# A change to a kernel

A Trainium2 kernel in raw Bass. Each change is traced through the code before it is run; then its result is given, and at the end why.

## The inputs

The reference program's inputs, by name, type and shape:

~~~text
x: float32 [12500, 32]
src: int32 [200000]
dst: int32 [200000]
edge_attr3_2x32: float32 [200000, 2, 32]
edge_attr_4: float32 [200000, 4]
edge_attr_8: float32 [200000, 8]
L0_gnn_W1: float32 [32, 32]
L0_gnn_b1: float32 [32]
L0_gnn_W2s: float32 [32, 64]
L0_gnn_b2s: float32 [64]
L0_gnn_W2d: float32 [32, 64]
L0_gnn_b2d: float32 [64]
L0_gnn_attn: float32 [1, 2, 32]
L2_gnn_W1: float32 [8, 64]
L2_gnn_b1: float32 [64]
L2_gnn_W2: float32 [64, 64]
L2_gnn_b2: float32 [64]
L2_gnn_W3: float32 [64, 256]
L2_gnn_b3: float32 [256]
L2_gnn_Ws: float32 [8, 8]
L2_gnn_Wv: float32 [8, 8]
L3_gnn_w: float32 [4, 32, 32]
L3_gnn_fc_w: float32 [1, 64]
L3_gnn_fc_b: float32 [1]
L3_gnn_bias: float32 [32]
~~~

## The kernel

This version passes the check below. Parts that the changes do not touch are left out, as marked.

~~~python
import concourse.bass as bass
from concourse import mybir
from contextlib import ExitStack
F32 = mybir.dt.float32
I32 = mybir.dt.int32
BF16 = mybir.dt.bfloat16
ALU = mybir.AluOpType
# ... lines 8 to 15 stand in the diff
NP = 128
NB = -(-NODES // NP)
TAIL = NODES - (NB - 1) * NP
NPAD = NB * NP
GR = 4
GROUPS = CH // GR
BIG = 1.0e30
HEADS0, HEADS3 = 2, 4
ATT = HEADS3 * FEAT
ATT_SUMS = ATT + HEADS3
ATT_ROW = ATT_SUMS + HEADS3
class Chain:
    def __init__(self, eng, sem):
        self.eng, self.sem, self.n = eng, sem, 0
    def link(self, ins):
        self.n += 1
        return ins.then_inc(self.sem, 1)
    def mark(self, ins):
        self.link(ins)
        return self.n
    def until(self, n):
        self.eng.wait_ge(self.sem, n)
    def join(self):
        self.eng.wait_ge(self.sem, self.n)
    def step(self, ins):
        self.link(ins)
        self.join()
    def restart(self):
        if self.n:
            self.join()
            self.eng.sem_clear(self.sem)
            self.n = 0
class Kernel:
    def __init__(self, nc, stack):
        self.nc, self.stack, self.sems, self.used, self.owned = nc, stack, {}, [], 0
    def sem(self, name):
        if name not in self.sems:
            self.sems[name] = self.stack.enter_context(self.nc.semaphore(name))
        if name not in self.used:
            self.used.append(name)
        return self.sems[name]
    def own(self, name):
        self.owned += 1
        return self.stack.enter_context(self.nc.semaphore(f"{name}_{self.owned}"))
    def recycle(self):
        names, self.used = self.used, []
        with self.nc.Block() as block:
            @block.sync
            def _(sp):
                for name in names:
                    sp.sem_clear(self.sems[name])
    def wait(self, eng, who, sem, value):
        if isinstance(value, int):
            if value > 0:
                eng.wait_ge(sem, value)
            return
        eng.wait_ge(sem, value)
        eng.sem_inc(self.sem("tick_" + who), 1)
def pairs(eng, body, first=0, end=PAIRS, ahead=False):
    if first == 0:
        body(0)
        first = 1
    with eng.Fori(first, end - ahead) as i:
        body(i)
    if ahead:
        body(end - 1)
def known_ge(t, n):
    return isinstance(t, int) and t >= n
def first_chunk(t):
    return isinstance(t, int) and t == 0
def first_pair(t):
    return isinstance(t, int) and t < 2
def cols(t):
    return bass.ds(t * CH, CH)
def build(nc, A, out):
    top = ExitStack()
    with top:
        K = Kernel(nc, top)
        names = {}
        def once(name):
            names[name] = names.get(name, 0) + 1
            return name if names[name] == 1 else f"{name}_{names[name]}"
        def sb(stack, name, shape, dt=F32):
            return stack.enter_context(nc.sbuf_tensor(once(name), shape, dt))
        def ps(stack, name, shape, dt=F32):
            return stack.enter_context(nc.psum_tensor(once(name), shape, dt))
        def dram(name, shape, dt=F32):
            return nc.dram_tensor(name, shape, dt, kind="Internal").ap()
        x = sb(top, "x", [NP, NB, FEAT])
        h = sb(top, "h", [NP, NB, FEAT])
        ident = sb(top, "ident", [128, 128])
        identb = sb(top, "identb", [128, 128], BF16)
        ones = sb(top, "ones", [128, 128])
        before = sb(top, "before", [128, 128])
        iota_row = sb(top, "iota_row", [128, 128], BF16)
# ... lines 111 to 117 stand in the diff
        has_dst = sb(top, "has_dst", [NP, NB])
        first_dst = sb(top, "first_dst", [NP, NB], I32)
        first_src = sb(top, "first_src", [NP, NB], I32)
        last_src = sb(top, "last_src", [NP, NB], I32)
        has_src = sb(top, "has_src", [NP, NB])
        base_src = sb(top, "base_src", [NP, NB])
        tab_s0 = dram("tab_s0", (NPAD, 64))
        tab_d0 = dram("tab_d0", (NPAD, 64))
        tab_h = dram("tab_h", (NPAD, FEAT))
        tab_h3 = dram("tab_h3", (NPAD, FEAT + HEADS3))
        tab_a3 = dram("tab_a3", (NPAD, HEADS3))
        en_rows = dram("en_rows", (EDGES, 64))
        ev_rows = dram("ev_rows", (EDGES + NPAD, 64))
        own_rows = dram("own_rows", (EDGES + NPAD, HEADS3))
        sums = dram("sums", (EDGES, FEAT))
        sums3 = dram("sums3", (EDGES, ATT_ROW))
        by_src = dram("by_src", (EDGES, 2), I32)
        def edge_rows(ap):
            if len(ap.shape) == 1:
                return ap.rearrange("(p c) -> p c", p=EP)
            if len(ap.shape) == 2:
                return ap.rearrange("(p c) f -> p c f", p=EP)
            return ap.rearrange("(p c) h f -> p c h f", p=EP)
        def node_rows(ap):
            return ap.rearrange("(b l) f -> l b f", l=NP)
        with ExitStack() as st:
            iota_i = sb(st, "iota_i", [128, 128], I32)
            pbase_i = sb(st, "pbase_i", [128, 1], I32)
            node_i = sb(st, "node_i", [NP, NB], I32)
            loaded, made, iotas = K.sem("loaded"), K.sem("made"), K.sem("iotas")
            chain_v, chain_p = K.sem("chain_v"), K.sem("chain_p")
            zeroed = K.sem("zeroed")
            block = st.enter_context(nc.Block())
            @block.sync
            def _(sp):
                sp.dma_start(src_i[:, :], edge_rows(A["src"])).then_inc(loaded, 16)
                sp.dma_start(dst_i[:, :], edge_rows(A["dst"])).then_inc(loaded, 16)
                full = (NB - 1) * NP
                sp.dma_start(x[:, 0:NB - 1, :], A["x"][0:full, :].rearrange("(b l) f -> l b f", l=NP)).then_inc(loaded, 16)
                sp.wait_ge(zeroed, 1)
                sp.dma_start(x[0:TAIL, NB - 1, :], A["x"][full:NODES, :]).then_inc(loaded, 16)
                sp.wait_ge(loaded, 64)
            @block.gpsimd
            def _(pool):
                c = Chain(pool, chain_p)
                nc.gpsimd.iota(iota_i[:, :], [[1, 128]], base=0, channel_multiplier=0).then_inc(iotas, 1)
                nc.gpsimd.iota(pbase_i[:, :], [[0, 1]], base=0, channel_multiplier=COLS).then_inc(iotas, 1)
                nc.gpsimd.iota(node_i[:, :], [[NP, NB]], base=0, channel_multiplier=1).then_inc(iotas, 1)
                c.link(nc.gpsimd.memset(ident[:, :], 0.0))
                c.step(nc.gpsimd.memset(before[:, :], 0.0))
                nc.gpsimd.affine_select(out=ident[:, :], in_=ident[:, :], compare_op=ALU.not_equal, fill=1.0,
                                        base=0, pattern=[[-1, 128]], channel_multiplier=1).then_inc(made, 1)
                nc.gpsimd.affine_select(out=before[:, :], in_=before[:, :], compare_op=ALU.is_ge, fill=1.0,
                                        base=0, pattern=[[-1, 128]], channel_multiplier=1).then_inc(made, 1)
                c.restart()
            @block.vector
            def _(dve):
                nc.vector.memset(zeros[:, :], 0.0)
                nc.vector.memset(x[:, NB - 1, :], 0.0).then_inc(zeroed, 1)
                nc.vector.memset(zbias[:, :], 0.0)
                nc.vector.memset(ones[:, :], 1.0)
                dve.wait_ge(iotas, 3)
                nc.vector.tensor_copy(node_of[:, :], node_i[:, :])
                nc.vector.tensor_copy(iota_row[:, :], iota_i[:, :])
                nc.vector.tensor_copy(pbase[:, :], pbase_i[:, :])
                dve.wait_ge(made, 2)
                nc.vector.tensor_copy(identb[:, :], ident[:, :])
        K.recycle()
        class EdgeMasks:
            def __init__(self, name, first_keys, last_keys):
                self.first_keys, self.last_keys = first_keys, last_keys
                self.cont = sb(top, "cont_" + name, [EP, COLS])
                self.endrow = sb(top, "endrow_" + name, [EP, 1], I32)
                self.fwd_row = sb(top, "fwd_row_" + name, [128, EP])
                self.fwd_all = sb(top, "fwd_all_" + name, [128, EP])
            def scratch(self, st, ends=None):
                self.ends = ends
                self.first_seg = ends.first_seg if ends else sb(st, "first_seg", [EP, COLS])
                self.key = sb(st, "key", [EP, COLS])
                self.nxt_i = sb(st, "nxt_i", [EP, 1], I32)
# ... lines 198 to 488 left out
        class Spread:
            def __init__(self, st, width, table, masks):
                self.masks = masks
                self.width, self.whole, self.table = width, table, edge_rows(table[0:EDGES, :])
# ... lines 493 to 553 left out
                @block.scalar
                def _(act):
                    act.wait_ge(shifted, 1)
                    nc.scalar.activation(e[:, :, :], e[:, :, :], ACT.Exp).then_inc(exped, 1)
                @block.vector
                def _(dve):
                    c = Chain(dve, chain_v)
                    def totals(r, flags, op0, op1):
                        for j in range(n_heads):
                            c.link(nc.vector.tensor_tensor_scan(run[:, j, :], flags[:, 0:COLS], e[:, j, :], -BIG if op1 == ALU.max else 0.0, op0, op1))
                        c.join()
                        for j in range(n_heads):
                            c.link(nc.vector.tensor_tensor_scan(tot[:, j, ::-1], flags[:, 1:COLS + 1][:, ::-1], run[:, j, ::-1], -BIG if op1 == ALU.max else 0.0, op0, ALU.max))
                        c.join()
                        dve.sem_inc(tot_done, 1)
                        dve.wait_ge(turned, r + 1)
                        comb = ALU.add if op1 == ALU.max else ALU.mult
                        c.link(nc.vector.tensor_tensor(edge_t[:, 0, :], turn[:, 0, 0:EP], flags_t[:, 0, :], comb))
                        c.link(nc.vector.tensor_tensor(edge_t[:, 1, :], turn[:, 1, 0:EP], flags_t[:, 1, :], comb))
                        none = -BIG if op1 == ALU.max else 0.0
                        c.link(nc.vector.memset(carry_t[:, 0, 0:1], none))
                        c.step(nc.vector.memset(carry_t[:, 1, EP:EP + 1], none))
                        c.link(nc.vector.tensor_tensor_scan(carry_t[:, 0, 1:EP + 1], flags_t[:, 2, :], edge_t[:, 0, :], none, comb, op1))
                        c.step(nc.vector.tensor_tensor_scan(carry_t[:, 1, 0:EP][:, ::-1], flags_t[:, 3, ::-1], edge_t[:, 1, ::-1], none, comb, op1))
                        dve.sem_inc(scanned, 1)
                        dve.wait_ge(backed, r + 1)
                        c.step(nc.vector.tensor_copy(carry[:, :, :], back[:, :, 0:n_heads]))
                        for side, member in enumerate((neg_first, neg_last) if op1 == ALU.max else (dst_ends.first_seg, dst_ends.last_seg)):
                            for j in range(n_heads):
                                c.link(nc.vector.scalar_tensor_tensor(tot[:, j, :], member[:, :], carry[:, side, j:j + 1], tot[:, j, :], comb, op1))
                            c.join()
                    flag_rows = (by_dst.fwd_row, dst_ends.bwd_row, by_dst.fwd_all, dst_ends.bwd_all)
                    for src_mask, dst_mask in ((by_dst.cont, neg_cont), (dst_ends.first_seg, neg_first), (dst_ends.last_seg, neg_last)):
                        c.link(nc.vector.tensor_scalar(dst_mask[:, 0:COLS], src_mask[:, :], BIG, -BIG, ALU.mult, ALU.add))
                    c.link(nc.vector.tensor_copy(same[:, 0:COLS], by_dst.cont[:, :]))
                    c.link(nc.vector.memset(neg_cont[:, COLS:], -BIG))
                    c.link(nc.vector.memset(same[:, COLS:], 0.0))
                    for n, row in enumerate(flag_rows):
                        c.link(nc.vector.tensor_scalar(flags_t[:, n, :], row[0:n_heads, :], BIG, -BIG, ALU.mult, ALU.add))
                    c.join()
                    totals(0, neg_cont, ALU.add, ALU.max)
                    nc.vector.tensor_tensor(e[:, :, :], e[:, :, :], tot[:, :, :], ALU.subtract).then_inc(shifted, 1)
                    for n, row in enumerate(flag_rows):
                        c.link(nc.vector.tensor_copy(flags_t[:, n, :], row[0:n_heads, :]))
                    c.join()
                    dve.wait_ge(exped, 1)
                    totals(1, same, ALU.mult, ALU.add)
                    c.step(nc.vector.tensor_scalar(tot[:, :, :], tot[:, :, :], floor, None, ALU.max))
                    c.step(nc.vector.reciprocal(run[:, :, :], tot[:, :, :]))
                    c.step(nc.vector.tensor_tensor(e[:, :, :], e[:, :, :], run[:, :, :], ALU.mult))
                    c.restart()
            K.recycle()
        def load(pairs_):
            loaded = K.sem("loaded")
            with nc.Block() as block:
                @block.sync
                def _(sp):
                    for target, source in pairs_:
                        sp.dma_start(target, source, allow_slow_non_contiguous=True).then_inc(loaded, 16)
                    sp.wait_ge(loaded, 16 * len(pairs_))
            K.recycle()
        def on_all(ap, n=NP):
            return ap.unsqueeze(0).to_broadcast([n, ap.shape[0]])
        ends_stack = ExitStack()
        dst_ends = SegmentEnds(ends_stack)
        e0 = ExitStack()
        alpha = sb(e0, "alpha", [EP, HEADS0, COLS])
        lo_s = sb(e0, "lo_s", [EP, COLS], BF16)
        hi_s = sb(e0, "hi_s", [EP, COLS], BF16)
        fd_stack = ExitStack()
        f_d = sb(fd_stack, "f_d", [NP, NB, 64])
        with ExitStack() as st:
            w = sb(st, "w_sd", [FEAT, 128])
            bias = sb(st, "b_sd", [NP, 128])
            f_s = sb(st, "f_s", [NP, NB, 64])
            load([(w[:, 0:64], A["L0_gnn_W2s"]), (w[:, 64:128], A["L0_gnn_W2d"]),
                  (bias[:, 0:64], on_all(A["L0_gnn_b2s"])), (bias[:, 64:128], on_all(A["L0_gnn_b2d"]))])
            def project(c, at, product):
                for half, f in enumerate((f_s, f_d)):
                    side = slice(64 * half, 64 * half + 64)
# ... lines 634 to 640 stand in the diff
            lo_d = sb(st, "lo_d", [EP, COLS], BF16)
            hi_d = sb(st, "hi_d", [EP, COLS], BF16)
            bits = sb(st, "bits", [EP, COLS], I32)
            attn = sb(st, "attn", [EP, 64])
            idx = [sb(st, f"idx{k}", [EP, CH], I32) for k in range(2)]
            en = [sb(st, f"en{k}", [EP, CH, 64]) for k in range(2)]
            en_back = [sb(st, f"en_back{k}", [EP, CH, 64]) for k in range(2)]
            zw = sb(st, "zw", [EP, CH, 64])
            hot_lo = [sb(st, f"hot_lo{k}", [EP, CH, 128], BF16) for k in range(2)]
            hot_hi = [sb(st, f"hot_hi{k}", [EP, CH, NB], BF16) for k in range(2)]
            counts = sb(st, "counts", [NP, NB])
            block_tot = sb(st, "block_tot", [NP, NB])
            start_of = sb(st, "start_of", [NP, NB])
            end_f = sb(st, "end_f", [NP, NB])
            cnt_ps = [ps(st, f"cnt_ps{k}", [NP, NB]) for k in range(2)]
            tot_ps = ps(st, "tot_ps", [NP, NB])
            pre_ps = ps(st, "pre_ps", [NP, NB])
            ev = Spread(st, 64, ev_rows, by_dst)
            by_dst.scratch(st, dst_ends)
            idx_in = [K.sem(f"idx_in{k}") for k in range(2)]
            gathered = [K.own(f"gathered{k}") for k in range(2)]
            placed = K.own("placed")
            stored = [K.sem(f"stored{k}") for k in range(2)]
            back_in = [K.sem(f"back_in{k}") for k in range(2)]
            cleared, scored, hots, counted, copied, summed, starts, chain_v, loaded = (
                K.sem(n) for n in ("cleared", "scored", "hots", "counted", "copied", "summed", "starts", "chain_v", "loaded"))
            block = st.enter_context(nc.Block())
            src_rows = edge_rows(A["src"])
            @block.sync
            def _(sp):
                sp.dma_start(attn[:, :], on_all(A["L0_gnn_attn"].rearrange("a h f -> (a h f)"), EP)).then_inc(loaded, 16)
                for k in range(2):
                    sp.dma_start(idx[k][:, :], src_rows[:, cols(k)]).then_inc(idx_in[k], 16)
                by_dst.load(sp)
                def body(i):
                    for k in range(2):
                        t = 2 * i + k
                        K.wait(sp, "sp", gathered[k], (i + 1) * (16 * CH))
                        sp.dma_start(edge_rows(en_rows)[:, cols(t), :], en[k][:, :, :]).then_inc(stored[k], 16)
                        if not known_ge(t, 2 * PAIRS - 2):
                            sp.dma_start(idx[k][:, :], src_rows[:, cols(t + 2)]).then_inc(idx_in[k], 16)
                pairs(sp, body, ahead=True)
                for k in range(2):
                    sp.wait_ge(stored[k], 16 * PAIRS)
            @block.gpsimd
            def _(pool):
                def body(i):
                    for k in range(2):
                        K.wait(pool, "pool", idx_in[k], i * 16 + 16)
                        K.wait(pool, "pool", stored[k], i * 16)
                        for g in range(CH):
                            pool.indirect_dma_start(en[k][:, g, :], None, tab_s0,
                                                    bass.IndirectOffsetOnAxis(ap=idx[k][:, g:g + 1], axis=0)).then_inc(gathered[k], 16)
                pairs(pool, body, end=EARLY)
                pool.wait_ge(cleared, 16 * PIECES)
                pool.wait_ge(starts, 1)
                ev.place(pool, lambda b: f_d[:, b, :], first_dst, tab_d0, dst_i[:, 0:1], placed)
                pairs(pool, body, first=EARLY)
            @block.scalar
            def _(act):
                zeroed_pieces = 0
                def bring(t, k, i):
                    K.wait(act, "act", scored, t - 1)
                    K.wait(act, "act", stored[k], i * 16 + 16)
                    act.dma_start(en_back[k][:, :, :], edge_rows(en_rows)[:, cols(t), :]).then_inc(back_in[k], 16)
                    ev.load(act, t, k)
                for k in range(2):
                    act.wait_ge(idx_in[k], 16)
                for table, width in ((ev_rows, 64), (own_rows, HEADS3)):
                    filled = edge_rows(table[0:EDGES, :]).rearrange("p c f -> p (c f)")
                    for n in range(COLS * width // FILL):
                        act.dma_start(filled[:, n * FILL:(n + 1) * FILL].rearrange("p (n r) -> p n r", r=zeros.shape[1]),
                                      zeros[:, :].unsqueeze(1).to_broadcast([EP, FILL // zeros.shape[1], zeros.shape[1]])).then_inc(cleared, 16)
                        zeroed_pieces += 1
                        act.wait_ge(cleared, 16 * zeroed_pieces)
                act.wait_ge(placed, ev.PLACED)
                bring(0, 0, 0)
                bring(1, 1, 0)
                ev.lay(act, 0, 0, 0)
                def body(i):
# ... lines 721 to 745 left out
            def _(dve):
# ... lines 747 to 760 left out
                def prefix(q, first, last, has, base):
# ... lines 762 to 775 left out
                    c.step(nc.vector.scalar_tensor_tensor(start_of[:, :], start_of[:, :], -float(EDGES), has[:, :], ALU.add, ALU.mult))
                    c.step(nc.vector.tensor_scalar(start_of[:, :], start_of[:, :], float(EDGES), None, ALU.add))
# ... lines 778 to 1048 left out
        agg = sb(top, "agg", [NP, NB, FEAT])
# ... lines 1050 to 1080 left out
        a_src = sb(top, "a_src", [NP, NB, HEADS3])
        first_key = sb(top, "first_key", [EP, 1], I32)
# ... lines 1083 to 1674 left out
def kernel(**inputs):
# ... lines 1676 to 1681 left out
    for name in _INS:
        a = _np.ascontiguousarray(inputs[name])
        if a.shape[0] == REAL_EDGES:
            rest = [(0, EDGES - REAL_EDGES)] + [(0, 0)] * (a.ndim - 1)
# ... lines 1686 to 1692 left out
~~~

## The check

Each version is built for the chip and then run in the instruction-level simulator with its race detector on. The run must end, and the outputs must be finite and agree with the reference within bounds. A version can fail by a data race, a semaphore race, a deadlock, NaN or inf, wrong values, a read of memory that it has not written, or a refusal by the build. The simulator fills memory that was never written with NaN and refuses most reads of bytes that still belong to an earlier tile.

## Change 1, to the kernel above

~~~diff
--- before.py
+++ after.py
@@ -8,8 +8,8 @@
 ACT = mybir.ActivationFunctionType
 AX = mybir.AxisListType
 NODES, REAL_EDGES, FEAT = 12500, 200000, 32
-EP = 128
-EDGES = EP * 1568
+EP = 126
+EDGES = EP * 1600
 COLS = EDGES // EP
 CH = 16
 PAIRS = COLS // (2 * CH)
@@ -111,7 +111,7 @@
         pbase = sb(top, "pbase", [128, 1])
         node_of = sb(top, "node_of", [NP, NB])
         zbias = sb(top, "zbias", [NP, 128])
-        zeros = sb(top, "zeros", [EP, 784])
+        zeros = sb(top, "zeros", [EP, 640])
         src_i = sb(top, "src_i", [EP, COLS], I32)
         dst_i = sb(top, "dst_i", [EP, COLS], I32)
         last_dst = sb(top, "last_dst", [NP, NB], I32)
@@ -634,7 +634,7 @@
                     c.link(nc.vector.tensor_tensor(f[:, at, :], product[:, :, side], bias[:, side].unsqueeze(1).to_broadcast([NP, SET, 64]), ALU.add))
             node_stage(lambda c, at: None, project, 128, h, w[:, :], normal="before",
                        stores=lambda at: [(node_rows(tab_s0)[:, at, :], f_s[:, at, :]), (node_rows(tab_d0)[:, at, :], f_d[:, at, :])])
-        FILL = 6272
+        FILL = 6400
         PIECES = COLS * 64 // FILL + COLS * HEADS3 // FILL
         EARLY = 12
         with ExitStack() as st:
~~~

### Trace

1. Hunks in order.
- Constants: `EP` 128 to 126, `EDGES` 200704 to 201600. Derived: `COLS` 1568 to 1600, `PAIRS` 49 to 50. Every `[EP, ...]` buffer, every `edge_rows` view and every `PAIRS` loop follows.
- `zeros` shape `[EP, 784]` to `[EP, 640]`.
- `FILL` 6272 to 6400, which feeds `PIECES` and the source and target of the clearing DMAs.

2. Arithmetic of the split. 126 * 1600 = 201600, at least `REAL_EDGES` = 200000, so the padding is 1600 rows against 704. `COLS // (2 * CH)` = 1600 / 32 = 50 exactly, so no column is lost. The `rest` expression `EDGES - REAL_EDGES` follows the constant. Real edges now end exactly at 125 * 1600, so partition 125 holds padding only. Does an all-padding row break the carries? `fwd_all` and `bwd_all` enter `carry_t` as flags over whole rows, so a row that lies inside one segment has a flag of its own. What the padding contains is left out. The printed scans need no real edge in a row.

3. Clearing loop. `COLS * 64` = 102400, / 6400 = 16 pieces; `COLS * HEADS3` = 6400, / 6400 = 1. `PIECES` = 17, matching the loop's 16 + 1. First piece covers columns 0..6399, piece 8 covers 51200..57599, the last of `ev_rows` 96000..102399. Each is viewed as `r=zeros.shape[1]` = 640, n = 10, and the source broadcasts `FILL // zeros.shape[1]` = 10. No remainder is left uncleared. After each DMA `act.wait_ge(cleared, 16 * zeroed_pieces)` runs, reaching 272; pool waits 16 * 17 = 272. The counts agree.

4. Does 126 partitions spoil a DMA count? The largest divisor up to 16 is 14 if the edge axis is the slowest on both sides. The Trainium skill's DMA page states that HWDGE posts one increment per used engine and the sequencer supplies the rest, so the full 16 still means all data landed. Each wait uses multiples of 16, so the smaller spray only slows the DMA.

5. The gather stage. Sync loads `idx[0]`, `idx[1]`; pool issues 16 indirect DMAs per chunk, `gathered[k]` +256. At i=0 sync waits 256, at i=25 6656, at i=49 12800 = 50 * 256. Pool splits at `EARLY` = 12, then runs 12..49. Sync with `ahead=True` peels i=49: t = 98, 99, and `known_ge(t, 98)` suppresses the index load. The loop's last trip, i=48, has t+2 = 98, 99, columns 1568..1599, in bounds. The final `stored[k]` wait is 800 = 16 * 50. No trip is missing, and the even `PAIRS` meets no parity test in these lines.

6. Are partitions 126 and 127 read unwritten? `src_i`, `dst_i`, `idx`, `en`, `hot_lo` are allocated with `EP`, so those tensors have no such rows. `attn` is broadcast with `on_all(..., EP)`. `zeros` is memset in whole. Node buffers keep `NP` = 128. `pbase`, `iota_row`, `ident` and `ones` remain 128 rows, fully written; whether each use beside an `EP` operand slices `0:EP` is decided in lines left out. This is a real build risk that stays open.

7. The attention scans. `turn[:, 0, 0:EP]`, `carry_t[:, 1, EP:EP + 1]`, `flags_t[:, n, :]` from `row[0:n_heads, :]` with row width `EP`, and `flags[:, 1:COLS + 1]` all use names, not 128. `neg_cont` and `same` get their extra column from `neg_cont[:, COLS:]` and `same[:, COLS:]` memsets. Width 126 and length 1600 agree with every printed operand.

8. Constants elsewhere. `pbase` uses `channel_multiplier=COLS`, giving 1600 * p, so the edge base follows. `-float(EDGES)` and its restoring addition both follow, and 201600 is below 2^24, exact in the fp32 ALU. `dram` tables use `EDGES`. A hidden chunk size that divides 1568 but not 1600 cannot be excluded from the printed lines.

9. Space. Each fp32 tensor of one `COLS` row grows 128 bytes per partition, each bf16 one 64. `e`, `run` and `tot` with two heads grow 768 bytes together if all live at once; `zeros` gives back 144 * 4 = 576 bytes. Growth is a few KiB; the total cannot be formed because many allocations are left out.

10. Weighing. No printed count, shape or wait breaks. The residual risks are a hard-coded 128-row operand beside an `EP` operand, a hidden divisor of 1568, and SBUF space; the first and third would be build refusals. The riskiest new access is the broadcast clearing source of 640 columns, closed by `FILL // zeros.shape[1]` = 10 with no remainder. The consistent use of `EP` and `COLS` favours a pass.

Verdict before the run: it passes the check (chance of passing: 66 in 100).

### Result

The version passed the check. It also gave the right result on a Trainium2 chip.

## Why change 1 passed

A near version produced NaN or inf:

~~~text
NonfiniteError: ev_rows has 120704 nan elements, 93.5515873015873%
~~~

From that version to this one:

~~~diff
--- before.py
+++ after.py
@@ -112,5 +112,5 @@
         node_of = sb(top, "node_of", [NP, NB])
         zbias = sb(top, "zbias", [NP, 128])
-        zeros = sb(top, "zeros", [EP, 784])
+        zeros = sb(top, "zeros", [EP, 640])
         src_i = sb(top, "src_i", [EP, COLS], I32)
         dst_i = sb(top, "dst_i", [EP, COLS], I32)
@@ -635,5 +635,5 @@
             node_stage(lambda c, at: None, project, 128, h, w[:, :], normal="before",
                        stores=lambda at: [(node_rows(tab_s0)[:, at, :], f_s[:, at, :]), (node_rows(tab_d0)[:, at, :], f_d[:, at, :])])
-        FILL = 6272
+        FILL = 6400
         PIECES = COLS * 64 // FILL + COLS * HEADS3 // FILL
         EARLY = 12
~~~

The clearing loop could most easily have broken, because its trip count floors: `for n in range(COLS * width // FILL)`. A `FILL` that does not divide the row leaves a tail unwritten, and `PIECES` floors alike, so the `cleared` wait still passes.

`COLS` is now 1600. With `FILL = 6400`, `ev_rows` takes 102400 / 6400 = 16 pieces and `own_rows` 6400 / 6400 = 1, neither with a remainder. `zeros` at 640 makes `FILL // zeros.shape[1]` exactly 10; 784 would not divide 6400.

The near version kept 6272 and 784. Its 16 pieces end at 100352, leaving 2048 floats, or 32 edge columns (1568 to 1599), in each partition of `ev_rows`; `own_rows` loses its last 128 floats. `PIECES` is 17 either way.

The message's 120704 at 93.55% implies a read of 129024 = 126 * 16 * 64 elements, one chunk. That is 1886 NaN rows of 2016; the other 130 were likely written by `ev.place`. The chunk is likely columns 1568 to 1583, loaded through `ev.load`, whose body is left out.

The rule, from the code and the check's NaN fill: every row that is read must first be cleared or placed, so `FILL` must divide both row lengths and the `zeros` width must divide `FILL`.

The trace in hindsight. Step 3 decided it: 16 + 1 pieces with no remainder, and a broadcast of 10. Its recounted figures hold, as do 6656, 12800 and 800 in step 5. The trace did not note that `PIECES` floors like the loop, so equal counts alone prove no coverage; its piece ranges do. Step 6 (128-row operands), step 8 (a hidden divisor of 1568) and step 9 (space) rested on left-out lines. The pass settles those doubts for this version: it was built, and its values agreed. Step 2's doubt about an all-padding last partition is settled likewise, and the chip run gave the right result too.

To carry over. When a change alters the row length of a buffer that is cleared in pieces, check that the piece size divides each new row length and that the source width divides the piece. A floored piece count that also feeds the wait cannot reveal an uncleared tail.
